# A change to a kernel

A Trainium2 kernel in Tile for eight cores. Each change is traced through the code before it is run; then its result is given, and at the end why.

## The inputs

From the reference program:

~~~python
kernel_name = 'mk_hybrid_d1_jaxref_r8_b0eea7'
~~~

The reference program's inputs, by name, type and shape, before any split over the cores:

~~~text
L0_attn_a_x: bfloat16 [4, 1024, 128]
L0_attn_a_Wv: bfloat16 [128, 256]
L0_attn_a_bv: bfloat16 [256]
L0_attn_a_Wg: bfloat16 [128, 256]
L0_attn_a_bg: bfloat16 [256]
L0_attn_a_Win: bfloat16 [128, 128]
L0_attn_a_bin_: bfloat16 [128]
L0_attn_a_Wout: bfloat16 [256, 128]
L0_attn_a_bout: bfloat16 [128]
L0_attn_a_g_qq: bfloat16 [128]
L0_attn_a_b_qq: bfloat16 [128]
L0_attn_a_g_qk: bfloat16 [128]
L0_attn_a_b_qk: bfloat16 [128]
L0_attn_a_g_lq: bfloat16 [128]
L0_attn_a_b_lq: bfloat16 [128]
L0_attn_a_g_lk: bfloat16 [128]
L0_attn_a_b_lk: bfloat16 [128]
L0_attn_b_q_w: bfloat16 [16, 64, 128]
L0_attn_b_q_b: bfloat16 [16, 1, 64]
L0_attn_b_k_w: bfloat16 [16, 64, 128]
L0_attn_b_k_b: bfloat16 [16, 1, 64]
L0_attn_b_v_w: bfloat16 [16, 64, 128]
L0_attn_b_v_b: bfloat16 [16, 1, 64]
L0_attn_b_l_w: bfloat16 [128, 1024]
L0_attn_b_l_b: bfloat16 [1, 128]
L0_ffn_Wr: bfloat16 [128, 8]
L0_ffn_W1: bfloat16 [8, 128, 512]
L0_ffn_b1: bfloat16 [8, 512]
L0_ffn_W2: bfloat16 [8, 512, 128]
L0_ffn_b2: bfloat16 [8, 128]
~~~

## The kernel

This version passes the check below.

~~~python
import numpy as np
import ml_dtypes
from concourse import mybir
import concourse.bass as bass
from concourse.libnrt import (
    PhysicalAddress,
    get_dma_mask_from_physical,
    logical_to_physical_core_id,
)
AF = mybir.ActivationFunctionType
ALU = mybir.AluOpType
AX = mybir.AxisListType
BF = mybir.dt.bfloat16
F32 = mybir.dt.float32
U32 = mybir.dt.uint32
POOL = mybir.EngineType.Pool
GROUPS = [list(range(8))]
C_ID, C_US, C_MD, C_ML, C_ONE, C_I8 = 0, 128, 256, 384, 512, 640
C_W = 648
CAP = 160.0
def input_shard_spec():
    return {
        "L0_attn_a_x": (("core_a", "core_b"), "hbm", None),
        "L0_attn_b_q_w": ("hbm", None, None),
        "L0_attn_b_q_b": ("hbm", None, None),
        "L0_attn_b_k_w": ("hbm", None, None),
        "L0_attn_b_k_b": ("hbm", None, None),
        "L0_attn_b_v_w": ("hbm", None, None),
        "L0_attn_b_v_b": ("hbm", None, None),
        "L0_attn_b_l_w": (None, "hbm"),
    }
def _const_table():
    t = np.zeros((128, C_W), np.float32)
    k = np.arange(128)[:, None]
    m = np.arange(128)[None, :]
    t[:, C_ID:C_ID + 128] = k == m
    t[:, C_US:C_US + 128] = k < m
    kt, mt = 4 * (k % 32) + k // 32, 4 * (m % 32) + m // 32
    t[:, C_MD:C_MD + 128] = ((kt // 32 == mt // 32) & (kt <= mt)) / 16.0
    t[:, C_ML:C_ML + 128] = kt // 32 < mt // 32
    t[:, C_ONE:C_ONE + 128] = 1.0
    t[:, C_I8:C_I8 + 8] = np.arange(8)[None, :]
    return t.astype(ml_dtypes.bfloat16)
def _first_engines(mask, n):
    out = 0
    for b in range(16):
        if mask >> b & 1 and n > 0:
            out |= 1 << b
            n -= 1
    assert n == 0
    return out
def _send_pair(tc, cc, sem, moves, n_eng=16):
    for arm in tc.SwitchCoreId([POOL], n=128):
        src = arm.pa.phys
        dst = src ^ 1
        pa = PhysicalAddress.from_phys(dst)
        mask = _first_engines(get_dma_mask_from_physical(src, dst), n_eng)
        o, i = moves(src & 1)
        cc.remote_dma(o, i, remote_sem=sem, pid=pa.pnc, routing_id=arm.pa.rid, dma_engine_mask=mask)
def kernel(tc, ins, outs):
    nc = tc.nc
    I = {k.replace("L0_", ""): v for k, v in ins.items()}
    out = outs[0]
    with (
        tc.sbuf_pool(name="const", bufs=1) as cp,
        tc.sbuf_pool(name="work", bufs=1) as wp,
    ):
        _body(tc, nc, I, out, cp, wp)
PE, ACT, DVE, SP = (mybir.EngineType.PE, mybir.EngineType.Activation, mybir.EngineType.DVE, mybir.EngineType.SP)
def _body(tc, nc, I, out, cp, wp):
    def CT(shape, name, dt=BF):
        return cp.tile(shape, dt, name=name)
    W = {}
    with tc.manual_schedule():
        nc.scalar.preload_act_table_set("natural_log_exp_and_others")
        x = CT([128, 4, 128], "x")
        nc.sync.dma_start(out=x[:], in_=I["attn_a_x"].rearrange("o (p s) d -> p (o s) d", s=4))
        C = CT([128, C_W], "C")
        ctab = nc.inline_tensor(_const_table(), name="ctab")
        nc.sync.dma_start(out=C[:], in_=ctab[:, :])
        win = CT([128, 128], "win")
        nc.sync.dma_start(out=win[:], in_=I["attn_a_Win"][:, :])
        rowa = CT([3, 128], "rowa")
        nc.sync.dma_start(out=rowa[0:1, :], in_=I["attn_a_bin_"].rearrange("(o c) -> o c", o=1))
        wv = CT([128, 256], "wv")
        nc.sync.dma_start(out=wv[:], in_=I["attn_a_Wv"][:, :])
        wg = CT([128, 256], "wg")
        nc.sync.dma_start(out=wg[:], in_=I["attn_a_Wg"][:, :])
        bvb = CT([1, 256], "bvb")
        nc.sync.dma_start(out=bvb[:], in_=I["attn_a_bv"].rearrange("(o c) -> o c", o=1))
        nc.sync.dma_start(out=rowa[1:3, :], in_=I["attn_a_bg"].rearrange("(r c) -> r c", c=128))
        rowb = CT([8, 128], "rowb")
        for r, nm in enumerate(["g_lk", "b_lk", "g_qq", "b_qq", "g_qk", "b_qk", "g_lq", "b_lq"]):
            nc.gpsimd.dma_start(out=rowb[r:r + 1, :], in_=I["attn_a_" + nm].rearrange("(o c) -> o c", o=1))
        rowc = CT([8, 128], "rowc")
        nc.gpsimd.dma_start(out=rowc[0:4, :], in_=I["attn_b_q_b"].rearrange("(a h) o p -> a (o h p)", h=2))
        nc.gpsimd.dma_start(out=rowc[4:8, :], in_=I["attn_b_k_b"].rearrange("(a h) o p -> a (o h p)", h=2))
        boutb = CT([128, 128], "boutb")
        nc.sync.dma_start(out=boutb[:], in_=I["attn_a_bout"].rearrange("(o c) -> o c", o=1).to_broadcast([128, 128]))
        wout = CT([128, 2, 128], "wout")
        nc.sync.dma_start(out=wout[:], in_=I["attn_a_Wout"].rearrange("(c p) d -> p c d", p=128))
        wr = CT([128, 8], "wr")
        nc.sync.dma_start(out=wr[:], in_=I["ffn_Wr"][:, :])
        b1r = CT([8, 512], "b1r")
        nc.sync.dma_start(out=b1r[:], in_=I["ffn_b1"][:, :])
        aw = {}
        for nm in ("q", "k", "v"):
            aw[nm] = CT([128, 4, 128], f"{nm}w")
            nc.sync.dma_start(out=aw[nm][:], in_=I[f"attn_b_{nm}_w"].rearrange("(a h) p d -> (h p) a d", h=2))
        lw = CT([128, 4, 128], "lw")
        nc.sync.dma_start(out=lw[:], in_=I["attn_b_l_w"].rearrange("c (a k) -> c a k", k=128))
        w1 = CT([128, 8, 512], "w1")
        w2 = CT([128, 8, 4, 128], "w2")
        for q in range(4):
            nc.sync.dma_start(out=w1[:, 2 * q:2 * q + 2, :], in_=I["ffn_W1"][2 * q:2 * q + 2].rearrange("e c h -> c e h"))
            nc.sync.dma_start(out=w2[:, 2 * q:2 * q + 2], in_=I["ffn_W2"][2 * q:2 * q + 2].rearrange("e (p k) c -> p e k c", k=4))
        b2blk = CT([32, 4, 128], "b2blk")
        nc.gpsimd.memset(b2blk[:], 0.0)
        for s in range(4):
            nc.sync.dma_start(out=b2blk[8 * s:8 * s + 8, s, :], in_=I["ffn_b2"][:, :])
        vbb = CT([128, 512], "vbb")
        nc.sync.dma_start(out=vbb[:], in_=I["attn_b_v_b"].rearrange("h o p -> o (h p)").to_broadcast([128, 512]))
        lbb = CT([128, 128], "lbb")
        nc.sync.dma_start(out=lbb[:], in_=I["attn_b_l_b"][:, :].to_broadcast([128, 128]))
        kvrecv = CT([128, 256], "kvrecv")
        kvdump = CT([128, 256], "kvdump")
        cntr = [CT([128, 8], f"cntr{i}", F32) for i in range(2)]
        cntd = [CT([128, 8], f"cntd{i}", F32) for i in range(2)]
        xoth = CT([128, 512], "xoth")
        proth = CT([128, 512], "proth")
        gath = CT([128, 8, 512], "gath")
        warm = CT([128, 512], "warm")
        nc.vector.memset(warm[:], 0.0)
        eps = CT([128, 1], "eps", F32)
        nc.vector.memset(eps[:], 1e-5)
        nc.gpsimd.memset(kvrecv[:], 0.0)
        nc.gpsimd.memset(kvdump[:], 0.0)
        for i in range(2):
            nc.gpsimd.memset(cntr[i][:], 0.0)
            nc.gpsimd.memset(cntd[i][:], 0.0)
        nc.vector.memset(gath[:], 0.0)
    shared = [kvrecv[:], kvdump[:], cntr[0][:], cntr[1][:], cntd[0][:], cntd[1][:], xoth[:], proth[:], gath[:]]
    with tc.collective(replica_groups=GROUPS, shared_outs=shared, sems=6) as cc:
        with tc.manual_schedule(engines={PE, ACT, DVE}):
            _compute(tc, nc, out, cp, wp, cc, dict(locals()))
def _compute(tc, nc, out, cp, wp, cc, L):
    x, C, rowa, rowb, rowc, win, wv, wg, bvb, wout, boutb, wr, b1r, w1, w2, b2blk, aw, lw, vbb, lbb = (
        L[k] for k in "x C rowa rowb rowc win wv wg bvb wout boutb wr b1r w1 w2 b2blk aw lw vbb lbb".split())
    kvrecv, kvdump, cntr, cntd, xoth, proth, gath, warm, eps = (
        L[k] for k in "kvrecv kvdump cntr cntd xoth proth gath warm eps".split())
    ident = C[:, C_ID:C_ID + 128]
    ustrict = C[:, C_US:C_US + 128]
    ones = C[:, C_ONE:C_ONE + 128]
    mm = nc.tensor.matmul
    def T(shape, dt, name):
        return wp.tile(shape, dt, name=name)
    def flat(t):
        return t[:].rearrange("p a b -> p (a b)")
    def ln_stats(src, nm):
        st = T([128, 4, 6], F32, "st" + nm)
        mv = T([128, 4, 2], F32, "mv" + nm)
        for s in range(4):
            nc.vector.bn_stats(st[:, s, :], src[:, s, :])
        for s in range(4):
            nc.vector.bn_aggr(mv[:, s, :], st[:, s, :])
        return mv
    def ln_apply(src, mv, nm):
        rs = T([128, 4], F32, "rs" + nm)
        xn = T([128, 4, 128], BF, "xn" + nm)
        nc.scalar.activation(rs[:], mv[:, :, 1], AF.Ln, bias=eps[:])
        nc.scalar.activation(rs[:], rs[:], AF.Exp, scale=-0.5)
        for s in range(4):
            eng = nc.gpsimd if s == 3 else nc.vector
            eng.tensor_scalar(xn[:, s, :], src[:, s, :], mv[:, s, 0:1], rs[:, s:s + 1], op0=ALU.subtract, op1=ALU.mult)
        return xn
    pp_cm = tc.psum_pool(name="ps1", bufs=1)
    pp = pp_cm.__enter__()
    def bank(dt=F32, n=512, tag="b", bufs=6):
        return pp.tile([128, n], dt, name=tag, tag=tag, bufs=bufs)
    def small(dt=F32, n=512):
        return bank(dt, n, "tr", 2)
    def keep_warm(n, small):
        wps = small()
        for _ in range(n):
            mm(wps[:], warm[:, 0:128], warm[:], start=True, stop=True)
    keep_warm(9, small)
    mv1 = ln_stats(x, "1")
    xn1 = ln_apply(x, mv1, "1")
    nc.scalar.preload_act_table_set("silu_and_others")
    cps = small(BF, 64)
    nc.tensor.transpose(cps[:, 0:3], rowa[:], C[0:3, C_ID:C_ID + 3])
    trp = small(BF)
    for s in range(4):
        nc.tensor.transpose(trp[:, s * 128:(s + 1) * 128], xn1[:, s, :], ident)
    cola = cp.tile([128, 3], F32, name="cola")
    xT = T([128, 512], BF, "xT1")
    def tok(ap, t, n=1):
        return ap[:, 128 * t:128 * (t + n)]
    def by_tile(ap):
        return ap.rearrange("c (s t q) -> c t s q", s=4, t=4)
    def by_row(ap):
        return ap.rearrange("c (t s q) -> c t s q", s=4, t=4)
    nc.vector.tensor_copy(by_row(xT[:]), by_tile(trp[:]))
    nc.vector.tensor_copy(cola[:], cps[:, 0:3])
    xsp = bank()
    mm(xsp[:], win[:], xT[:], start=True, stop=True)
    xs = T([128, 512], BF, "xs")
    nc.scalar.activation(xs[:], xsp[:], AF.Silu, bias=cola[:, 0:1])
    v = T([128, 4, 256], BF, "v")
    for h in range(2):
        vp = bank()
        for i in range(2):
            t = 2 * h + i
            mm(vp[:, i * 256:(i + 1) * 256], tok(xT[:], t), wv[:], start=True, stop=False)
            mm(vp[:, i * 256:(i + 1) * 256], ones[0:1, :], bvb[0:1, :], start=False, stop=True)
        nc.scalar.activation(v[:, 2 * h:2 * h + 2, :].rearrange("p a b -> p (a b)"), vp[:], AF.Silu)
    cpb = small(BF, 64)
    nc.tensor.transpose(cpb[:, 0:8], rowb[:], C[0:8, C_ID:C_ID + 8])
    colb = cp.tile([128, 8], F32, name="colb")
    nc.vector.tensor_copy(colb[:], cpb[:, 0:8])
    qk = {}
    for j, nm in enumerate(("lk", "qq", "qk", "lq")):
        qk[nm] = T([128, 512], BF, nm)
        nc.vector.tensor_scalar(qk[nm][:], xs[:], colb[:, 2 * j:2 * j + 1], colb[:, 2 * j + 1:2 * j + 2],
                                op0=ALU.mult, op1=ALU.add)
        if nm == "lk":
            lkp = small(BF)
            for t in range(4):
                nc.tensor.transpose(lkp[:, t * 128:(t + 1) * 128], tok(qk["lk"][:], t), ident)
            lkt = T([128, 512], BF, "lkt")
        if nm == "qq":
            nc.vector.tensor_copy(lkt[:], lkp[:])
    gT = T([128, 2, 512], BF, "gT")
    for e in range(2):
        gp = bank()
        mm(gp[:], wg[:, e * 128:(e + 1) * 128], xT[:], start=True, stop=True)
        nc.scalar.activation(gT[:, e, :], gp[:], AF.Silu, bias=cola[:, 1 + e:2 + e])
    nc.scalar.preload_act_table_set("natural_log_exp_and_others")
    kvp = bank()
    for t in range(4):
        mm(kvp[:, 0:256], lkt[:, t * 128:(t + 1) * 128], v[:, t, :], start=t == 0, stop=t == 3)
    kvs = T([128, 256], BF, "kvs")
    nc.vector.tensor_copy(kvs[:], kvp[:, 0:256])
    _send_pair(tc, cc, cc.sems[0], lambda odd: ((kvdump if odd else kvrecv)[:], kvs[:]))
    cc.wait_inc(cc.sems[0], 16, acquire=[kvrecv[:], kvdump[:]])
    qp = bank()
    lp = bank()
    for t in range(4):
        sl = slice(t * 128, (t + 1) * 128)
        mm(qp[:, sl], tok(qk["qk"][:], t), tok(qk["qq"][:], t), start=True, stop=True)
    for t in range(4):
        sl = slice(t * 128, (t + 1) * 128)
        mm(lp[:, sl], tok(qk["lk"][:], t), tok(qk["lq"][:], t), start=True, stop=True)
    kvt = T([128, 3, 256], BF, "kvt")
    kva = bank()
    for t in range(2):
        mm(kva[:, t * 256:(t + 1) * 256], lkt[:, t * 128:(t + 1) * 128], v[:, t, :], start=True, stop=True)
    kvb = bank()
    mm(kvb[:, 0:256], lkt[:, 256:384], v[:, 2, :], start=True, stop=True)
    md = C[:, C_MD:C_MD + 128].unsqueeze(1).to_broadcast([128, 4, 128])
    ml = C[:, C_ML:C_ML + 128].unsqueeze(1).to_broadcast([128, 4, 128])
    rm = T([128, 4, 128], BF, "rm")
    nc.vector.scalar_tensor_tensor(rm[:], qp[:].rearrange("p (a b) -> p a b", a=4), 0.0, md, op0=ALU.max, op1=ALU.mult)
    lm = T([128, 4, 128], BF, "lm")
    nc.vector.tensor_tensor(lm[:], lp[:].rearrange("p (a b) -> p a b", a=4), ml, op=ALU.mult)
    nc.scalar.activation(kvt[:, 0:2, :].rearrange("p a b -> p (a b)"), kva[:], AF.Copy)
    nc.scalar.activation(kvt[:, 2, :], kvb[:, 0:256], AF.Copy)
    nc.vector.tensor_tensor(rm[:], rm[:], rm[:], op=ALU.mult)
    nc.vector.tensor_tensor(lm[:], rm[:], lm[:], op=ALU.add)
    og = T([128, 2, 512], BF, "og")
    ops = [bank(), bank()]
    for e in range(2):
        es = slice(e * 128, (e + 1) * 128)
        for t in range(4):
            mm(tok(ops[e][:], t), v[:, t, es], lm[:, t, :], start=t == 0, stop=False, skip_group_check=True)
    for e in range(2):
        es = slice(e * 128, (e + 1) * 128)
        for t in range(3):
            mm(tok(ops[e][:], t + 1, 3 - t), kvt[:, t, es], tok(qk["lq"][:], t + 1, 3 - t),
               start=False, stop=False, skip_group_check=True)
        mm(ops[e][:], kvrecv[:, es], qk["lq"][:], start=False, stop=True, skip_group_check=True)
        nc.vector.tensor_tensor(by_tile(og[:, e, :]), by_row(ops[e][:]), by_row(gT[:, e, :]), op=ALU.mult)
    xpb = T([128, 4, 128], F32, "xpb")
    nc.gpsimd.tensor_tensor(xpb[:], x[:], boutb[:].unsqueeze(1).to_broadcast([128, 4, 128]), op=ALU.add)
    x1 = T([128, 4, 128], F32, "x1")
    yps = [bank(), bank()]
    for s in range(4):
        yp = yps[s // 2]
        for e in range(2):
            mm(yp[:, (s % 2) * 128:(s % 2 + 1) * 128], og[:, e, s * 128:(s + 1) * 128], wout[:, e, :], start=e == 0, stop=e == 1)
    for h in range(2):
        nc.vector.tensor_tensor(x1[:, 2 * h:2 * h + 2, :], yps[h][:, 0:256].rearrange("p (a b) -> p a b", a=2),
                                xpb[:, 2 * h:2 * h + 2, :], op=ALU.add)
    wT = {}
    KT = [cp.tile([128, 2, 1024], BF, name=f"KT{i}") for i in range(2)]
    for i in range(2):
        for g in range(2):
            nc.gpsimd.memset(KT[i][64 - 64 * g:128 - 64 * g, g, :], 0.0)
    b1c = cp.tile([128, 4, 8], F32, name="b1c")
    colc = cp.tile([128, 8], F32, name="colc")
    def prep_weights():
        cpc = small(BF, 64)
        nc.tensor.transpose(cpc[:, 0:8], rowc[:], C[0:8, C_ID:C_ID + 8])
        for k in range(4):
            nc.tensor.transpose(cpc[:, 8 + 8 * k:16 + 8 * k], b1r[:, k::4], C[0:8, C_ID:C_ID + 8])
        nc.scalar.activation(colc[:], cpc[:, 0:8], AF.Copy)
        nc.scalar.activation(b1c[:].rearrange("p a b -> p (a b)"), cpc[:, 8:40], AF.Copy)
        for nm in ("q", "k", "v", "l"):
            src = lw if nm == "l" else aw[nm]
            tp = bank(BF)
            for a in range(4):
                nc.tensor.transpose(tp[:, a * 128:(a + 1) * 128], src[:, a, :], ident)
            wT[nm] = T([128, 512], BF, "wT" + nm)
            nc.scalar.activation(wT[nm][:], tp[:], AF.Copy)
    def ffn(xr, nm, sem, cr, cd, outdt, bank, small, prep=None):
        mv = ln_stats(xr, "f" + nm)
        xn = ln_apply(xr, mv, "f" + nm)
        if prep:
            prep()
        else:
            keep_warm(16, small)
        trp = small(BF)
        for s in range(4):
            nc.tensor.transpose(trp[:, s * 128:(s + 1) * 128], xn[:, s, :], ident)
        xT = T([128, 512], BF, "xTf" + nm)
        nc.vector.tensor_copy(xT[:], trp[:])
        lg = small(F32, 32)
        for s in range(4):
            mm(lg[:, s * 8:(s + 1) * 8], xT[:, s * 128:(s + 1) * 128], wr[:], start=True, stop=True)
        hTs = {}
        def l1(e, dve=(3,)):
            hT = wp.tile([128, 4, 512], BF, name="hT", tag="hT", bufs=3)
            hTs[e] = hT
            for k in range(4):
                hp = bank()
                mm(hp[:], w1[:, e, k::4], xT[:], start=True, stop=True)
                if k in dve:
                    nc.vector.tensor_scalar(hT[:, k, :], hp[:], b1c[:, k, e:e + 1], 0.0, op0=ALU.add, op1=ALU.max)
                else:
                    nc.scalar.activation(hT[:, k, :], hp[:], AF.Relu, bias=b1c[:, k, e:e + 1])
        lg3 = lg[:].rearrange("p (s e) -> p s e", s=4)
        t8 = T([128, 4, 8], F32, "t8" + nm)
        ix = T([128, 4, 8], U32, "ix" + nm)
        for s in range(4):
            nc.vector.max(t8[:, s, :], lg3[:, s, :])
        for s in range(4):
            nc.vector.max_index(ix[:, s, :], t8[:, s, :], lg3[:, s, :])
        dd = T([128, 4, 8], F32, "dd" + nm)
        nc.vector.tensor_tensor(dd[:], lg3, t8[:, :, 0:1].to_broadcast([128, 4, 8]), op=ALU.subtract)
        ex = T([128, 4, 8], F32, "ex" + nm)
        ixf = T([128, 4, 2], F32, "ixf" + nm)
        nc.vector.tensor_copy(ixf[:], ix[:, :, 0:2])
        i8 = C[:, C_I8:C_I8 + 8].unsqueeze(1).to_broadcast([128, 4, 8])
        o1 = T([128, 4, 8], BF, "o1" + nm)
        M = T([128, 4, 8], BF, "M" + nm)
        nc.vector.tensor_tensor(o1[:], i8, ixf[:, :, 0:1].to_broadcast([128, 4, 8]), op=ALU.is_equal)
        nc.vector.tensor_tensor(M[:], i8, ixf[:, :, 1:2].to_broadcast([128, 4, 8]), op=ALU.is_equal)
        nc.vector.tensor_tensor(M[:], M[:], o1[:], op=ALU.add)
        ms = T([128, 8], BF, "ms" + nm)
        with nc.allow_low_precision(reason="small integers, exact in bf16"):
            nc.vector.tensor_reduce(ms[:], M[:].rearrange("p s e -> p e s"), op=ALU.add, axis=AX.X)
        l1(0, ())
        nc.scalar.activation(ex[:], dd[:], AF.Exp)
        cnt = small(F32, 64)
        mm(cnt[:, 0:8], ones, ms[:], start=True, stop=True)
        cs = T([128, 8], F32, "cs" + nm)
        nc.vector.tensor_copy(cs[:], cnt[:, 0:8])
        _send_pair(tc, cc, sem, lambda odd: ((cd if odd else cr)[:], cs[:]))
        cc.wait_inc(sem, 16, acquire=[cr[:], cd[:]])
        pos = small(F32, 64)
        for s in range(4):
            mm(pos[:, 8 * s:8 * s + 8], ustrict, ms[:], start=True, stop=s == 0)
            for k in range(s):
                mm(pos[:, 8 * s:8 * s + 8], ident, M[:, k, :], start=False, stop=k == s - 1)
        sm = T([128, 4], F32, "sm" + nm)
        nc.vector.tensor_reduce(sm[:], ex[:], op=ALU.add, axis=AX.X)
        rc = T([128, 4], F32, "rc" + nm)
        nc.vector.reciprocal(rc[:], sm[:])
        Wt = T([128, 4, 8], F32, "W" + nm)
        nc.vector.tensor_tensor(Wt[:], ex[:], M[:], op=ALU.mult)
        nc.vector.tensor_tensor(Wt[:], Wt[:], rc[:].unsqueeze(2).to_broadcast([128, 4, 8]), op=ALU.mult)
        l1(1, (0,))
        pb = T([128, 4, 8], F32, "pb" + nm)
        nc.vector.tensor_tensor(pb[:], pos[:, 0:32].rearrange("p (s e) -> p s e", s=4),
                                cr[:].unsqueeze(1).to_broadcast([128, 4, 8]), op=ALU.add)
        Wk = T([128, 4, 8], F32, "Wk" + nm)
        nc.vector.scalar_tensor_tensor(Wk[:], pb[:], CAP, Wt[:], op0=ALU.is_lt, op1=ALU.mult)
        Wb = T([128, 4, 8], BF, "Wb" + nm)
        nc.vector.tensor_copy(Wb[:], Wk[:])
        acc = T([128, 4, 128], F32, "acc" + nm)
        res = T([128, 4, 128], outdt, "res" + nm)
        def l2(e):
            y = bank()
            hT = hTs.pop(e)
            for s in range(4):
                for k in range(4):
                    mm(y[:, s * 128:(s + 1) * 128], hT[:, k, s * 128:(s + 1) * 128], w2[:, e, k, :],
                       start=k == 0, stop=k == 3)
            y3 = y[:].rearrange("p (s c) -> p s c", s=4)
            if e < 7:
                z = wp.tile([128, 4, 128], F32, name="z", tag="z", bufs=3)
                nc.vector.tensor_tensor(z[:], y3, Wk[:, :, e:e + 1].to_broadcast([128, 4, 128]), op=ALU.mult)
                nc.gpsimd.tensor_tensor(acc[:], acc[:], z[:], op=ALU.add)
            else:
                for s in range(4):
                    nc.vector.scalar_tensor_tensor(res[:, s, :], y3[:, s, :], Wk[:, s, e:e + 1], acc[:, s, :],
                                                   op0=ALU.mult, op1=ALU.add)
        wtp = small(BF, 128)
        nc.tensor.transpose(wtp[0:32, :], Wb[:].rearrange("p s e -> p (s e)"), ident)
        wt = T([32, 128], BF, "wt" + nm)
        nc.vector.tensor_copy(wt[:], wtp[0:32, :])
        bp = small()
        mm(bp[:], wt[:], b2blk[:].rearrange("p s c -> p (s c)"), start=True, stop=True)
        nc.vector.tensor_tensor(flat(acc), bp[:], flat(xr), op=ALU.add)
        for e in range(8):
            l2(e)
            if e < 6:
                l1(e + 2)
        return res
    x2 = ffn(x1, "1", cc.sems[1], cntr[0], cntd[0], F32, bank, small, prep_weights)
    keep_warm(16, small)
    mv3 = ln_stats(x2, "3")
    xn3 = ln_apply(x2, mv3, "3")
    tr3 = small(BF)
    for s in range(4):
        nc.tensor.transpose(tr3[:, s * 128:(s + 1) * 128], xn3[:, s, :], ident)
    xown = T([128, 512], BF, "xown")
    nc.vector.tensor_copy(xown[:], tr3[:])
    _send_pair(tc, cc, cc.sems[2], lambda odd: (xoth[:], xown[:]))
    cc.wait_inc(cc.sems[2], 16, acquire=[xoth[:]])
    x2b = T([128, 4, 128], F32, "x2b")
    nc.gpsimd.tensor_tensor(x2b[:], x2[:], lbb[:].unsqueeze(1).to_broadcast([128, 4, 128]), op=ALU.add)
    pp_cm.__exit__(None, None, None)
    halves = (xown, xoth)
    x3 = T([128, 4, 128], F32, "x3")
    with tc.psum_pool(name="ps2", bufs=1) as p2:
        def misc(n=512):
            return p2.tile([128, n], F32, name="misc", tag="misc", bufs=2)
        P = {"q": {}}
        def proj(nm, a, h, eng="dve"):
            ps = misc()
            mm(ps[:], wT[nm][:, a * 128:(a + 1) * 128], halves[h][:], start=True, stop=True)
            hs = slice(h * 512, (h + 1) * 512)
            c = a if nm == "q" else 4 + a
            if nm == "k":
                for g in range(2):
                    gs = slice(64 * g, 64 * g + 64)
                    nc.vector.tensor_scalar(KT[a % 2][gs, g, hs], ps[gs, :], colc[gs, c:c + 1], None, op0=ALU.add)
                return
            if h == 0:
                P[nm][a] = wp.tile([128, 1024], BF, name=f"{nm}T", tag=f"{nm}T", bufs=2)
            dst = P[nm][a][:, hs]
            if eng == "dve":
                nc.vector.tensor_scalar(dst, ps[:], colc[:, c:c + 1], None, op0=ALU.add)
            else:
                nc.scalar.activation(dst, ps[:], AF.Identity, bias=colc[:, c:c + 1])
        vt = T([128, 8, 512], BF, "vt")
        def vproj(t):
            ps = misc()
            mm(ps[:], halves[t // 4][:, (t % 4) * 128:(t % 4 + 1) * 128], wT["v"][:], start=True, stop=True)
            nc.vector.tensor_tensor(vt[:, t, :], ps[:], vbb[:], op=ALU.add)
        ctxT = T([128, 4, 1024], BF, "ctxT")
        S, E, Z, V, X = {}, {}, {}, {}, {}
        def scores(a, kt, h):
            s = p2.tile([128, 1024], F32, name="sc", tag="sc", bufs=2)
            for c in range(2):
                mm(s[:, c * 512:(c + 1) * 512], KT[a % 2][:, h, kt * 128:(kt + 1) * 128],
                   P["q"][a][:, c * 512:(c + 1) * 512], start=True, stop=True)
            if h == 0:
                Z[a, kt] = wp.tile([128, 2], F32, name="zz", tag="zz", bufs=4)
            e_ = wp.tile([128, 1024], BF, name="E", tag="E", bufs=8)
            nc.scalar.activation(e_[:], s[:], AF.Exp, scale=0.125, accum_out=Z[a, kt][:, h:h + 1])
            E[a, kt, h] = e_
        def vscale(a, kt):
            rz = wp.tile([128, 2], F32, name="rz", tag="rz", bufs=4)
            nc.vector.reciprocal(rz[:], Z[a, kt][:])
            vp = wp.tile([128, 2, 64], BF, name="vp", tag="vp", bufs=4)
            nc.vector.tensor_tensor(vp[:], vt[:, kt, a * 128:(a + 1) * 128].rearrange("p (h d) -> p h d", h=2),
                                    rz[:].unsqueeze(2).to_broadcast([128, 2, 64]), op=ALU.mult)
            V[a, kt] = vp
        def ctx(a, kt):
            if kt == 0:
                X[a] = [p2.tile([128, 512], F32, name=f"ctx{c}", tag=f"ctx{c}", bufs=1) for c in range(2)]
            for c in (1, 0):
                for h in range(2):
                    mm(X[a][c][64 * h:64 * h + 64, :], V[a, kt][:, h, :], E[a, kt, h][:, c * 512:(c + 1) * 512],
                       start=kt == 0, stop=kt == 7)
        def ctx_out(a):
            for c in (1, 0):
                if a == 3:
                    nc.scalar.activation(ctxT[:, a, c * 512:c * 512 + 256], X[a][c][:, 0:256], AF.Copy)
                    nc.vector.tensor_copy(ctxT[:, a, c * 512 + 256:c * 512 + 512], X[a][c][:, 256:512])
                else:
                    nc.vector.tensor_copy(ctxT[:, a, c * 512:(c + 1) * 512], X[a][c][:])
        LIN = {}
        def lin(a, c):
            if a == 0:
                LIN[c] = misc()
            for s in range(4):
                mm(LIN[c][:, s * 128:(s + 1) * 128], ctxT[:, a, c * 512 + s * 128:c * 512 + (s + 1) * 128],
                   wT["l"][:, a * 128:(a + 1) * 128], start=a == 0 and s == 0, stop=a == 3, skip_group_check=True)
        seq = [(a, kt) for a in range(4) for kt in range(8)]
        LAG = 2
        extra = {}
        def at(a, kt, f):
            extra.setdefault((a, kt), []).append(f)
        for t in range(8):
            at(0, max(t - 1, 0), lambda t=t: vproj(t))
        for a in range(3):
            at(a, 3, lambda a=a: proj("q", a + 1, 0))
            at(a, 4, lambda a=a: proj("q", a + 1, 1))
            at(a, 5, lambda a=a: proj("k", a + 1, 0))
            at(a, 6, lambda a=a: proj("k", a + 1, 1))
        for i, (a, c) in enumerate([(a, c) for a in range(3) for c in range(2)]):
            at(3, 2 + i if i < 6 else 7, lambda a=a, c=c: lin(a, c))
        proj("q", 0, 0, "act")
        proj("k", 0, 0)
        proj("q", 0, 1, "act")
        proj("k", 0, 1)
        for i, (a, kt) in enumerate(seq):
            scores(a, kt, 0)
            if i >= LAG:
                ctx(*seq[i - LAG])
                if seq[i - LAG][1] == 7:
                    ctx_out(seq[i - LAG][0])
            scores(a, kt, 1)
            if i >= 1:
                vscale(*seq[i - 1])
            for f in extra.get((a, kt), ()):
                f()
        vscale(*seq[-1])
        ctx(*seq[-2])
        ctx(*seq[-1])
        ctx_out(3)
        lin(3, 1)
        prs = T([128, 512], BF, "prs")
        nc.scalar.activation(prs[:, 0:256], LIN[1][:, 0:256], AF.Copy)
        nc.vector.tensor_copy(prs[:, 256:512], LIN[1][:, 256:512])
        _send_pair(tc, cc, cc.sems[3], lambda odd: (proth[:], prs[:]))
        cc.wait_inc(cc.sems[3], 16, acquire=[proth[:]])
        lin(3, 0)
        x3a = T([128, 512], F32, "x3a")
        nc.vector.tensor_tensor(x3a[:], LIN[0][:], flat(x2b), op=ALU.add)
        for h in range(2):
            hs = slice(h * 256, h * 256 + 256)
            nc.vector.tensor_tensor(flat(x3)[:, hs], x3a[:, hs], proth[:, hs], op=ALU.add)
    with tc.psum_pool(name="ps3", bufs=1) as p3:
        def bank3(dt=F32, n=512, tag="b", bufs=6):
            return p3.tile([128, n], dt, name=tag + "3", tag=tag, bufs=bufs)
        def small3(dt=F32, n=512):
            return bank3(dt, n, "tr", 2)
        x4 = ffn(x3, "2", cc.sems[4], cntr[1], cntd[1], BF, bank3, small3)
    x4f = x4[:].rearrange("p s c -> p (s c)")
    gs = cc.sems[5]
    for arm in tc.SwitchCoreId([POOL], n=512):
        r = arm.logical % 8
        if r == 0:
            cc.wait_inc(gs, 7 * 8, acquire=[gath[:]])
        else:
            src = arm.pa.phys
            dst = logical_to_physical_core_id(arm.logical - r, arm.node_id_4, trn_type="TRN2")
            pa = PhysicalAddress.from_phys(dst)
            mask = _first_engines(get_dma_mask_from_physical(src, dst), 8)
            cc.remote_dma(gath[:, r, :], x4f, remote_sem=gs, pid=pa.pnc, routing_id=arm.pa.rid, dma_engine_mask=mask)
    of = out.rearrange("b (g p s) d -> p (b g) (s d)", p=128, s=4)
    nc.scalar.dma_start(out=of[:, 0, :], in_=x4f)
    nc.sync.dma_start(out=of[:, 1:8, :], in_=gath[:, 1:8, :])
~~~

## The check

Each version is built for the chip and then run in the instruction-level simulator with its race detector on. The run must end, and the outputs must be finite and agree with the reference within bounds. A version can fail by a data race, a semaphore race, a deadlock, NaN or inf, wrong values, a read of memory that it has not written, or a refusal by the build. The simulator fills memory that was never written with NaN and refuses most reads of bytes that still belong to an earlier tile. Tile gives a tile its slot at its first write; tiles of one tag take their slots in the order in which the code first writes them, while other ready work may be reordered; a deadlock over slots is found when the kernel is built. The race detector takes semaphore waits and drains, with what follows from them, as order. Queue order serves between TensorE's matmuls and transposes, except in the row-tile case below; on another engine it does not order a compute instruction's write after an earlier compute instruction's read, whatever the distance. It also counts as data races, when nothing orders them, two engines on one PSUM bank and 32-partition quadrant, reads included; two matmuls from different row tiles of one tiling mode into one bank and quadrant; and two Pool instructions in which different Q7 cores both read or both write the same 16 partitions, the cores being counted from each operand's start partition. A wait on an engine's compute instruction covers its earlier compute instructions. Most reads of SBUF or PSUM bytes last written under another tensor's name are refused, padding included.

## Change 1, to the kernel above

~~~diff
--- before.py
+++ after.py
@@ -128,7 +128,7 @@
         cntd = [CT([128, 8], f"cntd{i}", F32) for i in range(2)]
         xoth = CT([128, 512], "xoth")
         proth = CT([128, 512], "proth")
-        gath = CT([128, 8, 512], "gath")
+        gaths = [CT([128, 8, 256], f"gath{h}") for h in range(2)]
         warm = CT([128, 512], "warm")
         nc.vector.memset(warm[:], 0.0)
         eps = CT([128, 1], "eps", F32)
@@ -138,16 +138,17 @@
         for i in range(2):
             nc.gpsimd.memset(cntr[i][:], 0.0)
             nc.gpsimd.memset(cntd[i][:], 0.0)
-        nc.vector.memset(gath[:], 0.0)
-    shared = [kvrecv[:], kvdump[:], cntr[0][:], cntr[1][:], cntd[0][:], cntd[1][:], xoth[:], proth[:], gath[:]]
-    with tc.collective(replica_groups=GROUPS, shared_outs=shared, sems=6) as cc:
+        for h in range(2):
+            nc.gpsimd.memset(gaths[h][:], 0.0)
+    shared = [kvrecv[:], kvdump[:], cntr[0][:], cntr[1][:], cntd[0][:], cntd[1][:], xoth[:], proth[:], gaths[0][:], gaths[1][:]]
+    with tc.collective(replica_groups=GROUPS, shared_outs=shared, sems=7) as cc:
         with tc.manual_schedule(engines={PE, ACT, DVE}):
             _compute(tc, nc, out, cp, wp, cc, dict(locals()))
 def _compute(tc, nc, out, cp, wp, cc, L):
     x, C, rowa, rowb, rowc, win, wv, wg, bvb, wout, boutb, wr, b1r, w1, w2, b2blk, aw, lw, vbb, lbb = (
         L[k] for k in "x C rowa rowb rowc win wv wg bvb wout boutb wr b1r w1 w2 b2blk aw lw vbb lbb".split())
-    kvrecv, kvdump, cntr, cntd, xoth, proth, gath, warm, eps = (
-        L[k] for k in "kvrecv kvdump cntr cntd xoth proth gath warm eps".split())
+    kvrecv, kvdump, cntr, cntd, xoth, proth, gaths, warm, eps = (
+        L[k] for k in "kvrecv kvdump cntr cntd xoth proth gaths warm eps".split())
     ident = C[:, C_ID:C_ID + 128]
     ustrict = C[:, C_US:C_US + 128]
     ones = C[:, C_ONE:C_ONE + 128]
@@ -164,15 +165,24 @@
         for s in range(4):
             nc.vector.bn_aggr(mv[:, s, :], st[:, s, :])
         return mv
-    def ln_apply(src, mv, nm):
+    def ln_apply(src, mv, nm, act=True):
         rs = T([128, 4], F32, "rs" + nm)
         xn = T([128, 4, 128], BF, "xn" + nm)
         nc.scalar.activation(rs[:], mv[:, :, 1], AF.Ln, bias=eps[:])
         nc.scalar.activation(rs[:], rs[:], AF.Exp, scale=-0.5)
-        for s in range(4):
-            eng = nc.gpsimd if s == 3 else nc.vector
-            eng.tensor_scalar(xn[:, s, :], src[:, s, :], mv[:, s, 0:1], rs[:, s:s + 1], op0=ALU.subtract, op1=ALU.mult)
+        if act:
+            nmr = T([128, 2], F32, "nmr" + nm)
+            nc.vector.scalar_tensor_tensor(nmr[:], mv[:, 2:4, 0], -1.0, rs[:, 2:4], op0=ALU.mult, op1=ALU.mult)
+        for s in range(2 if act else 4):
+            nc.vector.tensor_scalar(xn[:, s, :], src[:, s, :], mv[:, s, 0:1], rs[:, s:s + 1],
+                                    op0=ALU.subtract, op1=ALU.mult)
+        if act:
+            for s in (2, 3):
+                nc.scalar.activation(xn[:, s, :], src[:, s, :], AF.Identity, scale=rs[:, s:s + 1], bias=nmr[:, s - 2:s - 1])
         return xn
+    def transpose4(ps, xn):
+        for s in (0, 2, 1, 3):
+            nc.tensor.transpose(ps[:, s * 128:(s + 1) * 128], xn[:, s, :], ident)
     pp_cm = tc.psum_pool(name="ps1", bufs=1)
     pp = pp_cm.__enter__()
     def bank(dt=F32, n=512, tag="b", bufs=6):
@@ -183,15 +193,20 @@
         wps = small()
         for _ in range(n):
             mm(wps[:], warm[:, 0:128], warm[:], start=True, stop=True)
-    keep_warm(9, small)
+    keep_warm(8, small)
     mv1 = ln_stats(x, "1")
-    xn1 = ln_apply(x, mv1, "1")
+    xn1 = ln_apply(x, mv1, "1", act=False)
     nc.scalar.preload_act_table_set("silu_and_others")
+    vps = [bank(), bank()]
+    for h in range(2):
+        mm(vps[h][:].rearrange("p (a b) -> p a b", a=2), ones[0:1, :], bvb[0:1, :].unsqueeze(1).to_broadcast([1, 2, 256]),
+           start=True, stop=False, skip_group_check=True)
     cps = small(BF, 64)
     nc.tensor.transpose(cps[:, 0:3], rowa[:], C[0:3, C_ID:C_ID + 3])
     trp = small(BF)
     for s in range(4):
         nc.tensor.transpose(trp[:, s * 128:(s + 1) * 128], xn1[:, s, :], ident)
+    keep_warm(2, bank)
     cola = cp.tile([128, 3], F32, name="cola")
     xT = T([128, 512], BF, "xT1")
     def tok(ap, t, n=1):
@@ -200,42 +215,47 @@
         return ap.rearrange("c (s t q) -> c t s q", s=4, t=4)
     def by_row(ap):
         return ap.rearrange("c (t s q) -> c t s q", s=4, t=4)
+    nc.vector.tensor_copy(cola[:], cps[:, 0:3])
     nc.vector.tensor_copy(by_row(xT[:]), by_tile(trp[:]))
-    nc.vector.tensor_copy(cola[:], cps[:, 0:3])
     xsp = bank()
     mm(xsp[:], win[:], xT[:], start=True, stop=True)
+    cpb = small(BF, 64)
+    nc.tensor.transpose(cpb[:, 0:8], rowb[:], C[0:8, C_ID:C_ID + 8])
+    colb = cp.tile([128, 8], F32, name="colb")
+    nc.vector.tensor_copy(colb[:], cpb[:, 0:8])
     xs = T([128, 512], BF, "xs")
     nc.scalar.activation(xs[:], xsp[:], AF.Silu, bias=cola[:, 0:1])
     v = T([128, 4, 256], BF, "v")
     for h in range(2):
-        vp = bank()
         for i in range(2):
-            t = 2 * h + i
-            mm(vp[:, i * 256:(i + 1) * 256], tok(xT[:], t), wv[:], start=True, stop=False)
-            mm(vp[:, i * 256:(i + 1) * 256], ones[0:1, :], bvb[0:1, :], start=False, stop=True)
-        nc.scalar.activation(v[:, 2 * h:2 * h + 2, :].rearrange("p a b -> p (a b)"), vp[:], AF.Silu)
-    cpb = small(BF, 64)
-    nc.tensor.transpose(cpb[:, 0:8], rowb[:], C[0:8, C_ID:C_ID + 8])
-    colb = cp.tile([128, 8], F32, name="colb")
-    nc.vector.tensor_copy(colb[:], cpb[:, 0:8])
+            mm(vps[h][:, i * 256:(i + 1) * 256], tok(xT[:], 2 * h + i), wv[:], start=False, stop=i == 1,
+               skip_group_check=True)
+        nc.scalar.activation(v[:, 2 * h:2 * h + 2, :].rearrange("p a b -> p (a b)"), vps[h][:], AF.Silu)
+    keep_warm(2, small)
     qk = {}
-    for j, nm in enumerate(("lk", "qq", "qk", "lq")):
+    for nm in ("lk", "qq", "qk", "lq"):
+        j = ("lk", "qq", "qk", "lq").index(nm)
         qk[nm] = T([128, 512], BF, nm)
-        nc.vector.tensor_scalar(qk[nm][:], xs[:], colb[:, 2 * j:2 * j + 1], colb[:, 2 * j + 1:2 * j + 2],
-                                op0=ALU.mult, op1=ALU.add)
+        eng = nc.gpsimd if nm == "lq" else nc.vector
+        eng.tensor_scalar(qk[nm][:], xs[:], colb[:, 2 * j:2 * j + 1], colb[:, 2 * j + 1:2 * j + 2],
+                          op0=ALU.mult, op1=ALU.add)
         if nm == "lk":
             lkp = small(BF)
             for t in range(4):
                 nc.tensor.transpose(lkp[:, t * 128:(t + 1) * 128], tok(qk["lk"][:], t), ident)
             lkt = T([128, 512], BF, "lkt")
-        if nm == "qq":
+        if nm == "qk":
             nc.vector.tensor_copy(lkt[:], lkp[:])
     gT = T([128, 2, 512], BF, "gT")
     for e in range(2):
         gp = bank()
         mm(gp[:], wg[:, e * 128:(e + 1) * 128], xT[:], start=True, stop=True)
         nc.scalar.activation(gT[:, e, :], gp[:], AF.Silu, bias=cola[:, 1 + e:2 + e])
-    nc.scalar.preload_act_table_set("natural_log_exp_and_others")
+    qp = bank()
+    lp = bank()
+    for t in range(4):
+        sl = slice(t * 128, (t + 1) * 128)
+        mm(qp[:, sl], tok(qk["qk"][:], t), tok(qk["qq"][:], t), start=True, stop=True)
     kvp = bank()
     for t in range(4):
         mm(kvp[:, 0:256], lkt[:, t * 128:(t + 1) * 128], v[:, t, :], start=t == 0, stop=t == 3)
@@ -243,11 +263,6 @@
     nc.vector.tensor_copy(kvs[:], kvp[:, 0:256])
     _send_pair(tc, cc, cc.sems[0], lambda odd: ((kvdump if odd else kvrecv)[:], kvs[:]))
     cc.wait_inc(cc.sems[0], 16, acquire=[kvrecv[:], kvdump[:]])
-    qp = bank()
-    lp = bank()
-    for t in range(4):
-        sl = slice(t * 128, (t + 1) * 128)
-        mm(qp[:, sl], tok(qk["qk"][:], t), tok(qk["qq"][:], t), start=True, stop=True)
     for t in range(4):
         sl = slice(t * 128, (t + 1) * 128)
         mm(lp[:, sl], tok(qk["lk"][:], t), tok(qk["lq"][:], t), start=True, stop=True)
@@ -262,11 +277,14 @@
     rm = T([128, 4, 128], BF, "rm")
     nc.vector.scalar_tensor_tensor(rm[:], qp[:].rearrange("p (a b) -> p a b", a=4), 0.0, md, op0=ALU.max, op1=ALU.mult)
     lm = T([128, 4, 128], BF, "lm")
-    nc.vector.tensor_tensor(lm[:], lp[:].rearrange("p (a b) -> p a b", a=4), ml, op=ALU.mult)
+    nc.scalar.activation(flat(lm), lp[:], AF.Copy)
+    nc.vector.tensor_tensor(rm[:], rm[:], rm[:], op=ALU.mult)
+    nc.vector.tensor_tensor(lm[:], lm[:], ml, op=ALU.mult)
     nc.scalar.activation(kvt[:, 0:2, :].rearrange("p a b -> p (a b)"), kva[:], AF.Copy)
     nc.scalar.activation(kvt[:, 2, :], kvb[:, 0:256], AF.Copy)
-    nc.vector.tensor_tensor(rm[:], rm[:], rm[:], op=ALU.mult)
     nc.vector.tensor_tensor(lm[:], rm[:], lm[:], op=ALU.add)
+    nc.scalar.preload_act_table_set("natural_log_exp_and_others")
+    keep_warm(3, small)
     og = T([128, 2, 512], BF, "og")
     ops = [bank(), bank()]
     for e in range(2):
@@ -284,6 +302,7 @@
     nc.gpsimd.tensor_tensor(xpb[:], x[:], boutb[:].unsqueeze(1).to_broadcast([128, 4, 128]), op=ALU.add)
     x1 = T([128, 4, 128], F32, "x1")
     yps = [bank(), bank()]
+    keep_warm(2, small)
     for s in range(4):
         yp = yps[s // 2]
         for e in range(2):
@@ -317,11 +336,9 @@
         xn = ln_apply(xr, mv, "f" + nm)
         if prep:
             prep()
-        else:
-            keep_warm(16, small)
+        keep_warm(6 if prep else 12, small)
         trp = small(BF)
-        for s in range(4):
-            nc.tensor.transpose(trp[:, s * 128:(s + 1) * 128], xn[:, s, :], ident)
+        transpose4(trp, xn)
         xT = T([128, 512], BF, "xTf" + nm)
         nc.vector.tensor_copy(xT[:], trp[:])
         lg = small(F32, 32)
@@ -400,30 +417,33 @@
             if e < 7:
                 z = wp.tile([128, 4, 128], F32, name="z", tag="z", bufs=3)
                 nc.vector.tensor_tensor(z[:], y3, Wk[:, :, e:e + 1].to_broadcast([128, 4, 128]), op=ALU.mult)
-                nc.gpsimd.tensor_tensor(acc[:], acc[:], z[:], op=ALU.add)
+                eng = nc.gpsimd if e < 6 else nc.vector
+                eng.tensor_tensor(acc[:], acc[:], z[:], op=ALU.add)
             else:
                 for s in range(4):
                     nc.vector.scalar_tensor_tensor(res[:, s, :], y3[:, s, :], Wk[:, s, e:e + 1], acc[:, s, :],
                                                    op0=ALU.mult, op1=ALU.add)
-        wtp = small(BF, 128)
-        nc.tensor.transpose(wtp[0:32, :], Wb[:].rearrange("p s e -> p (s e)"), ident)
-        wt = T([32, 128], BF, "wt" + nm)
-        nc.vector.tensor_copy(wt[:], wtp[0:32, :])
-        bp = small()
-        mm(bp[:], wt[:], b2blk[:].rearrange("p s c -> p (s c)"), start=True, stop=True)
-        nc.vector.tensor_tensor(flat(acc), bp[:], flat(xr), op=ALU.add)
+        def bias2():
+            wtp = small(BF, 128)
+            nc.tensor.transpose(wtp[0:32, :], Wb[:].rearrange("p s e -> p (s e)"), ident)
+            wt = T([32, 128], BF, "wt" + nm)
+            nc.vector.tensor_copy(wt[:], wtp[0:32, :])
+            bp = small()
+            mm(bp[:], wt[:], b2blk[:].rearrange("p s c -> p (s c)"), start=True, stop=True)
+            nc.vector.tensor_tensor(flat(acc), bp[:], flat(xr), op=ALU.add)
         for e in range(8):
             l2(e)
+            if e == 0:
+                bias2()
             if e < 6:
-                l1(e + 2)
+                l1(e + 2, (3,) if e < 4 else ())
         return res
     x2 = ffn(x1, "1", cc.sems[1], cntr[0], cntd[0], F32, bank, small, prep_weights)
-    keep_warm(16, small)
+    keep_warm(10, small)
     mv3 = ln_stats(x2, "3")
     xn3 = ln_apply(x2, mv3, "3")
     tr3 = small(BF)
-    for s in range(4):
-        nc.tensor.transpose(tr3[:, s * 128:(s + 1) * 128], xn3[:, s, :], ident)
+    transpose4(tr3, xn3)
     xown = T([128, 512], BF, "xown")
     nc.vector.tensor_copy(xown[:], tr3[:])
     _send_pair(tc, cc, cc.sems[2], lambda odd: (xoth[:], xown[:]))
@@ -487,9 +507,8 @@
                        start=kt == 0, stop=kt == 7)
         def ctx_out(a):
             for c in (1, 0):
-                if a == 3:
-                    nc.scalar.activation(ctxT[:, a, c * 512:c * 512 + 256], X[a][c][:, 0:256], AF.Copy)
-                    nc.vector.tensor_copy(ctxT[:, a, c * 512 + 256:c * 512 + 512], X[a][c][:, 256:512])
+                if a == 3 and c == 1:
+                    nc.scalar.activation(ctxT[:, a, c * 512:(c + 1) * 512], X[a][c][:], AF.Copy)
                 else:
                     nc.vector.tensor_copy(ctxT[:, a, c * 512:(c + 1) * 512], X[a][c][:])
         LIN = {}
@@ -516,7 +535,6 @@
         proj("q", 0, 0, "act")
         proj("k", 0, 0)
         proj("q", 0, 1, "act")
-        proj("k", 0, 1)
         for i, (a, kt) in enumerate(seq):
             scores(a, kt, 0)
             if i >= LAG:
@@ -524,6 +542,8 @@
                 if seq[i - LAG][1] == 7:
                     ctx_out(seq[i - LAG][0])
             scores(a, kt, 1)
+            if i == 0:
+                proj("k", 0, 1)
             if i >= 1:
                 vscale(*seq[i - 1])
             for f in extra.get((a, kt), ()):
@@ -534,8 +554,7 @@
         ctx_out(3)
         lin(3, 1)
         prs = T([128, 512], BF, "prs")
-        nc.scalar.activation(prs[:, 0:256], LIN[1][:, 0:256], AF.Copy)
-        nc.vector.tensor_copy(prs[:, 256:512], LIN[1][:, 256:512])
+        nc.scalar.activation(prs[:], LIN[1][:], AF.Copy)
         _send_pair(tc, cc, cc.sems[3], lambda odd: (proth[:], prs[:]))
         cc.wait_inc(cc.sems[3], 16, acquire=[proth[:]])
         lin(3, 0)
@@ -550,18 +569,20 @@
         def small3(dt=F32, n=512):
             return bank3(dt, n, "tr", 2)
         x4 = ffn(x3, "2", cc.sems[4], cntr[1], cntd[1], BF, bank3, small3)
-    x4f = x4[:].rearrange("p s c -> p (s c)")
-    gs = cc.sems[5]
-    for arm in tc.SwitchCoreId([POOL], n=512):
-        r = arm.logical % 8
-        if r == 0:
-            cc.wait_inc(gs, 7 * 8, acquire=[gath[:]])
-        else:
-            src = arm.pa.phys
-            dst = logical_to_physical_core_id(arm.logical - r, arm.node_id_4, trn_type="TRN2")
-            pa = PhysicalAddress.from_phys(dst)
-            mask = _first_engines(get_dma_mask_from_physical(src, dst), 8)
-            cc.remote_dma(gath[:, r, :], x4f, remote_sem=gs, pid=pa.pnc, routing_id=arm.pa.rid, dma_engine_mask=mask)
     of = out.rearrange("b (g p s) d -> p (b g) (s d)", p=128, s=4)
-    nc.scalar.dma_start(out=of[:, 0, :], in_=x4f)
-    nc.sync.dma_start(out=of[:, 1:8, :], in_=gath[:, 1:8, :])
+    for h in range(2):
+        hs = slice(h * 256, h * 256 + 256)
+        gs = cc.sems[5 + h]
+        for arm in tc.SwitchCoreId([POOL], n=512):
+            r = arm.logical % 8
+            if r == 0:
+                cc.wait_inc(gs, 7 * 8, acquire=[gaths[h][:]])
+            else:
+                src = arm.pa.phys
+                dst = logical_to_physical_core_id(arm.logical - r, arm.node_id_4, trn_type="TRN2")
+                pa = PhysicalAddress.from_phys(dst)
+                mask = _first_engines(get_dma_mask_from_physical(src, dst), 8)
+                cc.remote_dma(gaths[h][:, r, :], flat(x4)[:, hs], remote_sem=gs, pid=pa.pnc, routing_id=arm.pa.rid,
+                              dma_engine_mask=mask)
+        nc.scalar.dma_start(out=of[:, 0, hs], in_=flat(x4)[:, hs])
+        nc.sync.dma_start(out=of[:, 1:8, hs], in_=gaths[h][:, 1:8, :])
~~~

### Trace

1. The diff, hunk by hunk.
- `gath` [128,8,512] becomes `gaths[0..1]` [128,8,256]. Memsets move to Pool, and `sems` goes from 6 to 7.
- `ln_apply` gains `act`: tile `nmr`, slices 2 and 3 on ScalarE, the Pool slice gone. `transpose4` is new.
- `keep_warm` counts change, some with tag "b". `vps` is seeded by one broadcast bias matmul per bank, and `wv` matmuls follow with `start=False`.
- `cola` and `colb` copies move; `lq` goes to Pool; the `lkt` copy goes after `qk`.
- `qp` matmuls move ahead of `kvp`; the `lp` product passes through a ScalarE copy; the table preload moves down.
- In `ffn`: `acc` adds for `e < 6` on Pool and `e == 6` on VectorE; the bias block becomes `bias2()`, called after `l2(0)`; `l1` gets other splits.
- `ctx_out`, `proj("k", 0, 1)` and `prs` are rearranged.
- The final gather runs in two halves with sems 5 and 6.

2. Gather buffers. Two tiles of 8*256*2 = 4096 bytes replace one of 8192 bytes, so there is no growth. `nc.gpsimd.memset(gaths[h][:], 0.0)` writes both before `cc` opens. `shared` lists both, and `L[k]` finds `gaths` in `locals()`. Sems used are 0 to 6, which is seven. Each half expects 7 senders of 8 increments, `7 * 8` = 56, with its own sem. The mask takes 8 engines. The columns `hs` are 0:256 and 256:512 in `of` and `flat(x4)`, and each half takes all 256 columns of the matching tile. Nothing is wrong here.

3. `ln_apply`. Is the ScalarE form equal to the old one? `nmr = (mean * -1) * rs` with shapes [128,2] for `mv[:, 2:4, 0]` and `rs[:, 2:4]`. Then `rs*src + nmr` is `(src - mean)*rs`. Indices `s - 2` are 0 and 1. The Trainium skill's page on ScalarE gives out = func(scale*in + bias) with per-partition operands, and names identity as a filler in every set, so the active table serves. ScalarE waits on `nmr`, which VectorE issues before its two slices; VectorE waits only on `rs`. There is no cycle. `transpose4` covers 0, 2, 1, 3, each column block once.

4. `vps` accumulation. Could the seed be lost? The seed writes all 512 columns of one bank with `start=True`: lhsT [1,128], rhs [1,2,256]. Both later matmuls have `start=False` and touch columns 0:256 and 256:512. The PSUM page of the Trainium skill says such a matmul adds where the bit is set. The seed set the bit on every column, and the `keep_warm(2, bank)` tile is another live tile in another bank. The sum is bias + xT·wv in both halves.

5. Slots of tag "b" (6). First writes run `vps0`, `vps1`, warm, `xsp`, `gp0`, `gp1`, `qp`, `kvp`, `lp`, `kva`, `kvb`, `ops0`, `ops1`. `qp` is the seventh and needs one release. The warm tile has no reader, and `xsp` and `vps` are read by ScalarE activations issued before `gT`. `kvp`, `lp`, `kva` and `kvb` take `vps0`, `vps1`, `xsp`, `gp` slots, whose readers wait only on PE work already issued. `ops0` and `ops1` need two of `qp`, `kvp`, `gp1` and the like, whose readers `rm`, `kvs` and the `gT` activation depend on no later PE work. No cycle appears.

6. Tag "tr" (2). `cps` and `trp` are followed by `cpb`. VectorE frees `cps` by `cola` first, then `trp` by `xT`; `cpb` comes on PE after `xsp`, which already needs `xT`. `lkp` is released by the `lkt` copy, which follows `qk` on VectorE and needs only `xs`, `colb` and the `lkp` transposes. `kvp` waits for `lkt`; no "tr" tile is wanted between. This closes.

7. `lq` on Pool reads SBUF only: `xs` and `colb`. It precedes the send and `wait_inc` in the code and needs nothing from the peer. `lp` reads it later. The `lm` route `nc.scalar.activation(flat(lm), lp[:], AF.Copy)`, then VectorE multiply by `ml`, then the add of `rm`, keeps the value apart from one bf16 rounding. Copy sits in every set, so running it under the silu set is sound.

8. The attention part. `proj("k", 0, 1)` now comes after `scores(0, 0, ·)`. It writes `KT[0]` columns 512:1024, first read at `kt` = 4. At `kt` 0 the read is columns 0:128. `ctx_out(3)` copies all of `X[3][1]` on ScalarE and `X[3][0]` on VectorE. `prs` is whole from `LIN[1]`. All covered.

9. The moved bias block. Who writes `acc` before its first read? Its only writers are two lines. One is in `l2`: `eng.tensor_tensor(acc[:], acc[:], z[:], op=ALU.add)`. The other is in `bias2`: `nc.vector.tensor_tensor(flat(acc), bp[:], flat(xr), op=ALU.add)`. `acc = T([128, 4, 128], F32, "acc" + nm)` only names the tile. Before the change the bias line ran ahead of the loop, so the first `l2` found bias plus residual.

10. First trip of the new loop, e = 0: `l2(e)` runs first. `y` is filled, `z = y3*Wk[..., 0]`, then `e < 6` puts `acc = acc + z` on Pool. No instruction earlier in the code writes `acc1`. Only after that does `if e == 0: bias2()` run. Is there an `e == 0` branch in `l2` that writes `acc` or delays the add? The branches are `if e < 7` and `else`; there is none.

11. Could scheduling save it? Pool is outside the manual schedule, so its add may be moved, but dependencies are taken in code order: the add reads and writes `acc` before `bias2`, so the bias write is held behind the add. The Pool add therefore reads 128*4*4 bytes per partition that no instruction has written under that name. The tile is unique in a `bufs=1` pool, so no earlier write fills them, and the simulator has NaN there.

12. What follows: `bias2` then overwrites all of `acc` with `bp + xr`. The NaN would be erased, and expert 0's contribution with it. Trips e = 1 to 5 add on Pool, e = 6 on VectorE, and e = 7 writes `res`. So even with harmless initial bytes, `res` would lack expert 0. The second `ffn` repeats this with `acc2`.

13. Ranking. The first fault, certain on every schedule and every core, is the read of unwritten `acc1` in `l2(0)`. The NaN it puts into `acc` for a moment, and the wrong sum after the overwrite, come behind it. The other hunks close. The forecast is a failure by a read of never-written memory, with NaN on the way or wrong values as the lesser possibilities.

Verdict before the run: it reads memory that it has not written, or goes out of bounds (chance of passing: 3 in 100).

### Result

The version read memory that it had not written, or went out of bounds.

~~~text
concourse.bass_interp.WorkerFailure: Worker process crashed during simulation: 5 (exit code 1)
Worker 5 raised RuntimeError: Attempt to read data for sbuf tensor acc1_779 (id: 93) accessed memory that's uninitialized
~~~

## Trying a fix

Steps 9 to 11 found this fault: the message's `acc1_779` is `acc` of the first `ffn`, read by the Pool add of `l2(0)` before `bias2()` fills it. The repair places the bias write between expert 0's matmuls and that add; `acc2` is mended alike.

~~~diff
--- before.py
+++ after.py
@@ -415,4 +415,6 @@
                        start=k == 0, stop=k == 3)
             y3 = y[:].rearrange("p (s c) -> p s c", s=4)
+            if e == 0:
+                bias2()
             if e < 7:
                 z = wp.tile([128, 4, 128], F32, name="z", tag="z", bufs=3)
@@ -434,6 +436,4 @@
         for e in range(8):
             l2(e)
-            if e == 0:
-                bias2()
             if e < 6:
                 l1(e + 2, (3,) if e < 4 else ())
~~~

`bias2` now writes all of `acc` before the first add, and its PE work still follows expert 0's sixteen matmuls. It takes two "tr" slots, whose earlier tiles `cnt` and `pos` are read by then, while `y` holds one "b" slot that `bias2` does not want. No new tile is added. The remaining risk is a fault after the first `ffn` that the crash hid, in the attention part or the split gather; the trace closed both, so passing is likely. Chance of passing: 88 in 100.

The patched version passed the check.

The run confirms that the fault is gone and that no second one hid behind it in the simulator; the patched version was not run on a chip. The patch cures the fault in both `ffn` calls, which share the code. The place between expert 0's matmuls and the add is not the only one that does so: the bias block ahead of the loop, as before change 1, also fills `acc` before the first add, but it would take back the move. It keeps `bias2()` behind expert 0's matmuls, but gives up having it behind that expert's multiply and add: on VectorE the write of `z` now follows the bias work. No run tested the other hunks alone.

## Why change 1 failed

The deciding rule, no read of memory not yet written, comes from the check and the message; the order comes from the code. Before change 1 the bias line stood ahead of the loop, so the first add found `acc` filled.

A chip would be harmed too, though the version was not run on one. With dependencies in code order, the later bias write replaces all of `acc`, so expert 0's term is lost in both `ffn` calls whatever the stale bytes held.

The trace in hindsight. Steps 9 to 11 decided it, by listing the writers of `acc` and running the trip e = 0. The count in step 11, "128*4*4 bytes per partition", is right: `acc` is [128, 4, 128] in fp32, so the read is 4*128*4 = 2048 bytes per partition. The passing run also bears out, in the simulator, the seeded `vps` banks and the two-half gather, and its build bears out the absence of a slot deadlock argued in steps 5 and 6, all as parts of one version.

To carry over. When the block that initialises an accumulator is moved into the loop that adds to it, run the first trip by hand and check that the initialising write precedes the first read-modify-write.
